# A change to a kernel

A Trainium2 kernel in raw Bass. Each change is traced through the code before it is run; then its result is given, and at the end why.

## The inputs

The reference program's inputs, by name, type and shape:

~~~text
x: float32 [32, 128, 128]
ctx_1024: float32 [32, 77, 128]
mask_BxS2_bk0: bool [32, 77]
L0_attn_w_qkv: float32 [384, 128]
L0_attn_w_out: float32 [128, 128]
L0_xattn_Wk: float32 [128, 128]
L0_xattn_Wv: float32 [128, 128]
L0_xattn_bv: float32 [128]
L0_xattn_Wq: float32 [128, 128]
L0_xattn_bq: float32 [128]
L0_xattn_Wo: float32 [128, 128]
L0_xattn_bo: float32 [128]
L0_ffn_router_kernel_DE: float32 [128, 8]
L0_ffn_kernel_gating_EDF: float32 [8, 128, 256]
L0_ffn_kernel_up_EDF: float32 [8, 128, 256]
L0_ffn_kernel_down_EFD: float32 [8, 256, 128]
L1_attn_P_q: float32 [16, 128, 64]
L1_attn_P_k: float32 [16, 128, 64]
L1_attn_P_v: float32 [16, 128, 64]
L1_attn_P_o: float32 [16, 128, 64]
L1_xattn_Wq: float32 [128, 128]
L1_xattn_bq: float32 [128]
L1_xattn_Wk: float32 [128, 128]
L1_xattn_bk: float32 [128]
L1_xattn_Wv: float32 [128, 128]
L1_xattn_bv: float32 [128]
L1_xattn_Wo: float32 [128, 128]
L1_xattn_bo: float32 [128]
L1_ffn_gate_w: float32 [128, 8]
L1_ffn_w1: float32 [8, 128, 512]
L1_ffn_b1: float32 [8, 512]
L1_ffn_w2: float32 [8, 512, 128]
L1_ffn_b2: float32 [8, 128]
L1_ffn_gamma: float32 [128]
L1_ffn_beta: float32 [128]
L2_attn_ln_g: float32 [128]
L2_attn_ln_b: float32 [128]
L2_attn_in_proj_w: float32 [512, 128]
L2_attn_conv_w: float32 [256, 1, 4]
L2_attn_conv_b: float32 [256]
L2_attn_x_proj_w: float32 [96, 256]
L2_attn_dt_proj_w: float32 [256, 64]
L2_attn_dt_proj_b: float32 [256]
L2_attn_A_log: float32 [256, 16]
L2_attn_D: float32 [256]
L2_attn_out_proj_w: float32 [128, 256]
L2_attn_dim_reduce_w: float32 [128, 256]
L2_attn_dim_reduce_b: float32 [128]
L2_attn_glu_w: float32 [256, 128]
L2_attn_glu_b: float32 [256]
L2_xattn_wq: float32 [128, 128]
L2_xattn_bq: float32 [128]
L2_xattn_wk: float32 [128, 128]
L2_xattn_bk: float32 [128]
L2_xattn_wv: float32 [128, 128]
L2_xattn_bv: float32 [128]
L2_xattn_wo: float32 [128, 128]
L2_xattn_bo: float32 [128]
L2_ffn_gate_w: float32 [128, 8]
L2_ffn_w0: float32 [128, 128]
L2_ffn_b0: float32 [128]
L2_ffn_w1: float32 [128, 128]
L2_ffn_b1: float32 [128]
L3_attn_Wq: float32 [128, 128]
L3_attn_bq: float32 [128]
L3_attn_Wk: float32 [128, 128]
L3_attn_bk: float32 [128]
L3_attn_Wv: float32 [128, 128]
L3_attn_bv: float32 [128]
L3_attn_Wo: float32 [128, 128]
L3_attn_bo: float32 [128]
L3_xattn_Wq: float32 [128, 128]
L3_xattn_Wkv: float32 [256, 128]
L3_xattn_Wout: float32 [128, 128]
L3_xattn_bout: float32 [128]
L3_ffn_w1: float32 [512, 128]
L3_ffn_conv_w: float32 [512, 1, 3]
L3_ffn_conv_b: float32 [512]
L3_ffn_w2: float32 [128, 512]
~~~

## The kernel

This version passes the check below. Parts that the changes do not touch are left out, as marked.

~~~python
from contextlib import ExitStack
import numpy as np
import concourse.bass as bass
from concourse import mybir
ALU = mybir.AluOpType
ACT = mybir.ActivationFunctionType
AX = mybir.AxisListType
F32 = mybir.dt.float32
BF16 = mybir.dt.bfloat16
U32 = mybir.dt.uint32
U8 = mybir.dt.uint8
B, T, D, C = 32, 128, 128, 77
NB = 4
STREAMS = 2
PASSES = B // (NB * STREAMS)
N = NB * T
NC_ = NB * C
H, DH = 16, 8
# ... lines 19 to 21 left out
DI, NS, DTR, DC = 256, 16, 64, 4
HID = 512
# ... lines 24 to 27 left out
PRE_D = 17
NESTED = ("L1f", "L2a")
LAST = 12
SCRATCH = 10304
ROWS = 128
USED = 72
# ... lines 34 to 49 left out
    half = DH // 2
# ... lines 51 to 54 left out
    return np.repeat(cos, H, axis=0), np.repeat(sin, H, axis=0)
def maximum_picker():
    out = np.zeros((128, H), np.float32)
    for part in range(3):
# ... lines 59 to 118 left out
    p["L3f"] = {"w1": w["L3_ffn_w1"].T, "conv": k_tiles(w["L3_ffn_conv_w"].reshape(HID, 3)),
                "convb": k_tiles(w["L3_ffn_conv_b"][:, None]), "w2": k_tiles(w["L3_ffn_w2"].T)}
# ... lines 121 to 133 left out
    def value(self, signal, name, i, ahead=0, by=1):
# ... lines 135 to 138 left out
SIGNALS = dict(
    mask="DVE: the masked keys' row of a stream",
    top="DVE: maxima of scores", top_p="Pool: a step of the maxima's parts", top_t="PE: transposed maxima",
# ... lines 142 to 148 stand in the diff
    scores="PE: scores", shift="DVE: a step of the softmax's shift", prob="ACT: exponentials",
    prob_d="DVE: masked products of the linear attention",
    turn="PE: transposed probabilities", turned="ACT: they are in SBUF", pv="PE: probabilities times values",
# ... lines 152 to 164 stand in the diff
    rb1="an odd pair of rows of B is on all partitions",
    wq="query parts are in DRAM", wk="key parts are in DRAM", wm="the masked keys' row is in DRAM",
    rq0="query stacks, heads 0 to 3", rq1="query stacks, heads 4 to 7",
# ... lines 168 to 173 left out
def declare(nc, ins, out, cols, rows, ctx):
    m = SharedNames()
    m.ins, m.out, m.cols, m.rows = ins, out, cols, rows
    def sb(name, shape, dt=F32):
        return ctx.enter_context(nc.sbuf_tensor("sb_" + name, shape, dt))
    m.W = {st: sb("weights_" + st, [128, width]) for st, (width, _) in cols.items()}
    m.brow3 = sb("bias_rows", [128, 128], BF16)
# ... lines 181 to 186 left out
    m.wsc = sb("wsc", [128, 8])
    m.carrier = sb("carrier", [128, 6])
    m.xin = [sb(f"xin{s}", [128, NB, D]) for s in range(STREAMS)]
    m.x = [sb(f"x{s}", [128, NB, D]) for s in range(STREAMS)]
    m.xn = [sb(f"xn{s}", [128, NB, D]) for s in range(STREAMS)]
    m.xT = [sb(f"xT{s}", [128, N]) for s in range(STREAMS)]
    m.ctxT = [sb(f"ctxT{s}", [128, NC_]) for s in range(STREAMS)]
    m.st = [sb(f"st{s}", [128, NB, 6]) for s in range(STREAMS)]
# ... lines 195 to 200 stand in the diff
    m.pick = sb("pick", [128, H], BF16)
    m.zerob = sb("zerob", [128, 128], BF16)
    m.topp = [sb(f"topp{s}", [128, ROWS], BF16) for s in range(STREAMS)]
    m.topT = [sb(f"topT{s}", [128, 2, T], BF16) for s in range(STREAMS)]
    def dram(name, n):
        return [nc.dram_tensor(f"{name}{s}", (ROWS, H, n), BF16, kind="Internal").ap() for s in range(STREAMS)]
    m.dq, m.dk = dram("query_parts", N), dram("key_parts", N)
    m.db = [nc.dram_tensor(f"state_rows{s}", [NS, N], F32, kind="Internal").ap() for s in range(STREAMS)]
    m.dkc, m.dkm = dram("context_key_parts", NC_), dram("masked_key_parts", NC_)
    m.bank = [[ctx.enter_context(nc.psum_tensor(f"bank{s}{k}", [128, 512], F32)) for k in range(4)]
              for s in range(STREAMS)]
    m.sem = [{name: ctx.enter_context(nc.semaphore(f"s_{name}{s}")) for name in [*SIGNALS, *LANDINGS]}
             for s in range(STREAMS)]
    m.s_w = {st: ctx.enter_context(nc.semaphore("s_w_" + st)) for st in cols}
    m.s_rows = ctx.enter_context(nc.semaphore("s_rows"))
    m.s_xin = [ctx.enter_context(nc.semaphore(f"s_xin{s}")) for s in range(STREAMS)]
    m.s_ctx = [ctx.enter_context(nc.semaphore(f"s_ctx{s}")) for s in range(STREAMS)]
    m.s_mask = [ctx.enter_context(nc.semaphore(f"s_mask_in{s}")) for s in range(STREAMS)]
    m.s_out = [ctx.enter_context(nc.semaphore(f"s_stored{s}")) for s in range(STREAMS)]
    m.s_pre_d = ctx.enter_context(nc.semaphore("s_pre_d"))
    m.s_pre_a = ctx.enter_context(nc.semaphore("s_pre_a"))
    m.s_pre_pe = ctx.enter_context(nc.semaphore("s_pre_pe"))
    m.s_pre_p = ctx.enter_context(nc.semaphore("s_pre_p"))
    m.s_fill = ctx.enter_context(nc.semaphore("s_fill"))
    return m
def cut(t, at, *shape):
    n = int(np.prod(shape))
    v = t[:, at:at + n]
    if len(shape) == 2:
        return v.rearrange("p (a b) -> p a b", b=shape[1])
    if len(shape) == 3:
        return v.rearrange("p (a b c) -> p a b c", b=shape[1], c=shape[2])
    return v
class Attention:
    def __init__(self, m, key):
        self.key, self.m = key, m
# ... lines 237 to 244 left out
        self.scale = float(self.dh) ** -0.5
# ... lines 246 to 250 left out
        self.early = [t for t, x in enumerate(self.tiles(0)) if self.ctx and x[0][0] in "kv"]
        tiles = self.tiles(0)
        self.main = [t for t in range(len(tiles)) if t not in self.early]
        self.before = 0.5 * len(self.main) + 1.2
    def time(self, tick):
        whole = self.before + self.period * self.blocks + 1
# ... lines 257 to 272 left out
    def w(self, name, lo=0, hi=None):
        at, width = self.col[name]
# ... lines 275 to 282 left out
        at = 8192 if self.wide else 4096
# ... lines 284 to 302 left out
    def tiles(self, block):
# ... lines 304 to 311 left out
        for n, dst in (("q", self.q), ("k", self.k)):
            bias = self.w(n + "b") if n + "b" in self.col else None
# ... lines 314 to 321 left out
        last = {}
# ... lines 323 to 339 left out
def attention_project_pe(pe, g, m, A, free, block, t):
# ... lines 341 to 343 left out
    bank = m.bank[s][k]
    g.wait_free(pe, free, s, k)
    src = m.ctxT[s] if kind[0] == "C" or (kind[0] == "V" and A.ctx) else m.xT[s]
# ... lines 347 to 356 left out
        last = pe.matmul(bank[:, 0:n], w, src[:, 0:n], start=True, stop=True)
    last.then_inc(*g.one("proj", (A.key, block, t)))
    free[s, k] = (A.taker(t, kind), (A.key, block, t))
# ... lines 360 to 365 left out
def attention_pe(pe, g, m, A, free):
# ... lines 367 to 375 left out
    def output(block):
# ... lines 377 to 389 left out
        free[s, 3] = ("x_upd", (A.key, block))
# ... lines 391 to 412 left out
        free[s, 2] = ("turned", (A.key, block, u))
# ... lines 414 to 423 left out
        free[s, 3] = ("norm", (A.key, block, u, "n"))
# ... lines 425 to 448 left out
def attention_project_act(act, g, m, A, block, t):
    s = g.s
    name, kind, _w, bias, dst = A.tiles(block)[t]
# ... lines 452 to 454 left out
    bank = m.bank[s][A.bank(t)]
# ... lines 456 to 459 left out
        for half in range(2):
# ... lines 461 to 484 left out
        act.activation(A.p(s, k), A.p(s, k), ACT.Exp, scale=A.scale)\
# ... lines 486 to 519 left out
        name, kind, _w, bias, dst = A.tiles(block)[t]
        me = (A.key, block, t)
        bank = m.bank[s][A.bank(t)]
# ... lines 523 to 602 left out
        self.key, self.m = key, m
# ... lines 604 to 610 left out
        self.scale = float(DH) ** -0.5
# ... lines 612 to 615 left out
        self.before = 7.0 if self.ctx else 10.0 if self.rotated else 9.0
        self.last = self.units + self.pv_lag + 2
        self.early = ["k", "v"] if self.ctx else []
        self.main = ["q"] if self.ctx else ["q", "qs", "k", "ks", "v"] if self.rotated else ["q", "k", "v"]
        self.bank = {}
# ... lines 621 to 654 left out
        at, width = self.col[name]
# ... lines 656 to 676 left out
        at = 8768 if name == "q" else 9536
        return cut(self.m.big[s], at, 768).bitcast(BF16)[:, 0:3 * n].rearrange("p (i n) -> p i n", n=n)
    def whole(self, s, name, k=0):
        return cut(self.m.big[s], (0 if name == "q" else 4096) + 512 * k, N if name == "q" else self.n)
# ... lines 681 to 698 left out
    bank = m.bank[s][k]
    src = m.ctxT[s] if A.ctx and name != "q" else m.xT[s]
# ... lines 701 to 708 left out
        free[s, k] = ("proj_a", (A.key, "v"))
    else:
        n = A.n if name[0] == "k" else N
        last = pe.matmul(bank[:, 0:n], A.w(name), src[:, 0:n], start=True, stop=True)
        free[s, k] = ("proj_d", (A.key, name, "turned" if A.rotated else "phi" if A.linear else "rest"))
# ... lines 714 to 732 left out
        bank = A.psum(s, ("scores", u))
# ... lines 734 to 750 left out
        bank = A.psum(s, ("shifted", u))
# ... lines 752 to 767 left out
        bank = m.bank[s][3]
# ... lines 769 to 776 left out
        free[s, 3] = ("heads", (A.key, u // 4))
# ... lines 778 to 784 left out
        free[s, k] = ("norm", (A.key, group, "n"))
# ... lines 786 to 792 left out
        free[s, k] = ("ctx_a", (A.key, 0, 0))
# ... lines 794 to 803 left out
        free[s, 3] = ("x_upd", (A.key, 0))
# ... lines 805 to 834 left out
    bank = m.bank[s][A.bank["v"]]
    act.activation(A.v(s)[:, :, :, 0:DH], bank[0:A.Tk, :].rearrange("p (b h d) -> p b h d", b=NB, d=DH), ACT.Copy)\
       .then_inc(*g.one("proj_a", (A.key, "v")))
def heads_high_act(act, g, m, A, name):
    s = g.s
    parts = A.parts(s, name)
    if A.linear or A.rotated:
# ... lines 842 to 845 left out
        ins = act.activation(parts[:, 0, :], A.whole(s, name), ACT.Copy)
    else:
        act.wait_ge(*g.at("proj", (A.key, name)))
        src = m.bank[s][A.bank[name]][:, 0:parts.shape[2]]
        if A.bias(name) is None:
            ins = act.activation(parts[:, 0, :], src, ACT.Copy)
        else:
            ins = act.activation(parts[:, 0, :], src, ACT.Identity, bias=A.bias(name))
# ... lines 854 to 867 left out
def heads_act(act, g, m, A):
# ... lines 869 to 879 left out
    def probabilities(u):
# ... lines 881 to 883 left out
        act.activation(A.pT(s, u).rearrange("p a b -> p (a b)"), A.psum(s, ("shifted", u))[0:A.Tk, :], ACT.Exp,
                       scale=A.scale).then_inc(*g.one("prob", (A.key, u)))
# ... lines 886 to 927 left out
def heads_rest_dve(dve, g, m, A, name):
    s = g.s
    parts = A.parts(s, name)
    dve.wait_ge(*g.at("proj_a", (A.key, name, "high")))
    if A.linear or A.rotated:
        ins = dve.tensor_tensor(A.whole(s, name), A.whole(s, name), parts[:, 0, :], ALU.subtract)
    else:
        src = m.bank[s][A.bank[name]][:, 0:parts.shape[2]]
        if A.bias(name) is None:
            ins = dve.tensor_tensor(A.whole(s, name), src, parts[:, 0, :], ALU.subtract)
        else:
            ins = dve.scalar_tensor_tensor(out=A.whole(s, name), in0=src, scalar=A.bias(name), in1=parts[:, 0, :],
# ... lines 940 to 943 left out
    parts = A.parts(s, name)
# ... lines 945 to 956 left out
def heads_dve(dve, g, m, A, base):
# ... lines 958 to 1003 left out
    def add():
        dve.wait_ge(*g.at("out", (A.key, 0)))
        src = m.x
        if base is m.xin:
            dve.wait_ge(*g.context_at())
            src = base
# ... lines 1010 to 1056 left out
        top, rest, parts, me = A.top(s, group), A.rest(s), m.topp[s], (A.key, group)
# ... lines 1058 to 1060 left out
        pool.tensor_tensor(parts[:, 0:H], top, m.const["ones"][:, 0:H], ALU.mult).then_inc(*g.one("top_p", me + ("high",)))
# ... lines 1062 to 1064 left out
        pool.tensor_tensor(parts[:, H:2 * H], rest, m.const["ones"][:, 0:H], ALU.mult).then_inc(*g.one("top_p", me + ("mid",)))
# ... lines 1066 to 1071 left out
    dst = A.dram(s, name)[0:USED].rearrange("(i j d) h n -> (d h) i j n", i=3, j=3)
# ... lines 1073 to 1105 left out
def norm_dve(dve, g, m, key, src, dst, made=None):
    s = g.s
    yield 0.0 if made is None else 0.02
    if made is not None:
        dve.wait_ge(*g.at("ln_xn", made))
# ... lines 1111 to 1115 left out
        last = dve.bn_stats(m.st[s][:, b, :], src[s][:, b, :])
# ... lines 1117 to 1120 left out
    for b in range(NB):
        last = dve.bn_aggr(m.mv[s][:, b, :], m.st[s][:, b, :])
    last.then_inc(*g.one("ln_aggr", key))
    yield 0.004 if made is None else 0.024
# ... lines 1125 to 1142 stand in the diff
    if key == "L3f":
        pe.wait_ge(*g.at("ff_d", "r3"))
    else:
        pe.wait_ge(*g.at("ln_xn", (key + "i" if key in NESTED else key)))
    g.wait_free(pe, free, s, 2)
    for b in range(NB):
        last = pe.transpose(m.bank[s][2][:, b * T:(b + 1) * T], src[s][:, b, :], m.const["ident"])
    last.then_inc(*g.one("ln_tr", key))
    free[s, 2] = ("ln_xT", key)
def turn_act(act, g, m, key, gain=None, shift=None):
# ... lines 1153 to 1155 left out
    if gain is None:
        act.activation(m.xT[s][:, :], m.bank[s][2][:, :], ACT.Copy).then_inc(*g.one("ln_xT", key))
# ... lines 1158 to 1160 left out
class Router:
    def __init__(self, m, key):
        self.m, self.key = m, key
        at = m.cols[key][1]["r"][0]
        self.w = m.W[key][:, at:at + E]
    def part(self, s, at, *shape):
        return cut(self.m.small[s], at, *shape)
# ... lines 1168 to 1175 left out
        last = pe.matmul(m.bank[s][3][:, E * b:E * b + E], m.xT[s][:, b * T:(b + 1) * T], R.w,
                         start=True, stop=True)
    last.then_inc(*g.one("rt_pe", R.key))
    free[s, 3] = ("rt_d", (R.key, "shift"))
# ... lines 1180 to 1224 left out
        last = dve.max(top(s)[:, b, :], p(s)[:, b, :])
# ... lines 1226 to 1230 left out
        last = dve.max_index(m.idx[s][:, b, :], top(s)[:, b, :], p(s)[:, b, :])
# ... lines 1232 to 1240 left out
        step("one", dve.tensor_scalar(a2(s), a1(s), 1.0, None, ALU.add))
# ... lines 1242 to 1283 left out
        self.m, self.key = m, key
# ... lines 1285 to 1289 left out
        at = self.col[name][0]
        return self.m.W[self.key][:, at + lo:at + hi]
    def h(self, s, e, f):
        return cut(self.m.big[s], 2048 * (e % 2) + 512 * f, N)
# ... lines 1294 to 1311 left out
        free[s, 0] = ("ff_a", (X.key, "cwT"))
# ... lines 1313 to 1319 left out
        free[s, 3] = ("dn_d", (X.key, "b2"))
# ... lines 1321 to 1409 left out
class Mamba:
    def __init__(self, m):
        self.m, self.key = m, "L2a"
        self.col = m.cols["L2a"][1]
    def w(self, name, lo=0, hi=None):
        at, width = self.col[name]
# ... lines 1416 to 1430 left out
    def y1(self, s):
        return cut(self.m.big[s], 5424, N)
    def h(self, s, k):
        return self.m.xn[s].rearrange("p b d -> p (b d)") if k == 3 else cut(self.m.big[s], 6448 + 512 * k, N)
    def rest(self, s):
        return cut(self.m.big[s], 5424, N)[0:96]
    def rows(self, s):
# ... lines 1438 to 1447 stand in the diff
        return self.h(s, 1)[0:DTR]
    def mo(self, s, way):
        return self.m.xT[s][:, :] if way == 0 else self.dl(s, 0)
    def at(self, way, part):
        return 0.06 + 0.45 * (way + part)
    def scan_at(self, way, n, part=0.0):
        return self.at(way, 0.15 + 0.8 * (n + part) / NS)
# ... lines 1455 to 1457 left out
def mamba_pe(pe, g, m, M, free):
    s = g.s
    for k in range(4):
        yield 0.05 + 0.001 * k
        pe.wait_ge(*g.at("ln_xT", "L2a"))
# ... lines 1463 to 1465 left out
        free[s, k] = ("mb_d", ("xi", k)) if k < 2 else ("mb_a", ("sz", k - 2))
    for way in range(2):
# ... lines 1468 to 1471 left out
        for half in range(2):
# ... lines 1473 to 1475 left out
        free[s, 0] = ("mb_d", ("rest", way))
        g.wait_free(pe, free, s, 1)
        for half in range(2):
# ... lines 1479 to 1481 left out
        free[s, 1] = ("mb_a", ("dtT", way))
        yield M.at(way, 0.05)
        pe.wait_ge(*g.at("mb_a", ("dtT", way)))
        for half in range(2):
# ... lines 1486 to 1490 left out
        def spread(n):
            row = n + NS
            if n == 0:
                pe.wait_ge(*g.at("mb_d", ("parts", way)))
# ... lines 1495 to 1501 stand in the diff
            yield M.scan_at(way, n, 0.6)
            pe.wait_ge(*g.at("sc_d", (way, n, "out", 0)))
# ... lines 1504 to 1510 left out
        free[s, 2] = ("mb_d", ("yd", way, 0))
        free[s, 3] = ("sc_d", (way, NS - 1, "scan", 1))
        yield M.at(way, 0.98)
        free[s, 0] = ("sc_d", (way, NS - 1, "scan", 0))
        g.wait_free(pe, free, s, 0)
        for half in range(2):
# ... lines 1517 to 1520 left out
        free[s, 0] = ("mb_a", ("mo", way))
# ... lines 1522 to 1524 left out
    for way in range(2):
        last = pe.matmul(m.bank[s][1][:, :], M.w("dim", 128 * way, 128 * way + 128), M.mo(s, way),
                         start=way == 0, stop=way == 1)
    last.then_inc(*g.one("mb_pe", "dim"))
    free[s, 1] = ("mb_a", "gelu")
    yield 0.975
    pe.wait_ge(*g.at("mb_a", "gelu"))
    row = m.rows["glu"]
    for pair in range(2):
        bank = m.bank[s][2 + pair]
# ... lines 1535 to 1544 left out
def mamba_act(act, g, m, M):
    s = g.s
    for half in range(2):
# ... lines 1548 to 1551 left out
    for way in range(2):
        for half in range(2):
# ... lines 1554 to 1558 left out
        act.activation(M.rows(s), m.bank[s][0][96:96 + NS, :], ACT.Copy).then_inc(*g.one("mb_a", ("rows", way)))
        act.wait_ge(*g.at("mb_pe", ("xdt", way)))
        act.activation(M.dtT(s), m.bank[s][1][0:DTR, :], ACT.Copy).then_inc(*g.one("mb_a", ("dtT", way)))
        for half in range(2):
# ... lines 1563 to 1566 left out
        for half in range(2):
# ... lines 1568 to 1571 left out
        for n in range(NS):
            for half in range(2):
# ... lines 1574 to 1577 left out
                else:
                    act.wait_ge(*g.at("sc_d", (way, n - 1, "scan", half)))
# ... lines 1580 to 1592 stand in the diff
    yield 0.967
    act.wait_ge(*g.at("mb_pe", "dim"))
    act.activation(M.u(s, 0), m.bank[s][1][:, :], ACT.Gelu, bias=M.w("dimb"))\
# ... lines 1596 to 1602 left out
def mamba_pool(pool, g, m, M):
    s = g.s
    yield 0.04
    for half in range(2):
        for at in (0, T + 3):
            last = pool.memset(M.xi(s, half)[:, :, at:at + 3], 0.0)
    last.then_inc(*g.one("proj_p", ("L2a", "pad")))
    for way in range(2):
        for n in range(NS):
            for half in range(2):
# ... lines 1613 to 1621 left out
                elif n >= 2:
                    pool.wait_ge(*g.at("sc_y1", (way, n - 2)))
                pool.tensor_tensor(M.h(s, 2 * (n % 2) + half), M.b_rows(s, n // 2)[:, n % 2, :], M.du(s, half), ALU.mult)\
                    .then_inc(*g.one("sc_in", (way, n, half)))
            if n >= 1:
                yield M.scan_at(way, n - 1, 1.2)
                mamba_sum(pool, g, M, way, n - 1)
        yield M.scan_at(way, NS - 1, 1.2)
# ... lines 1630 to 1645 stand in the diff
        yield M.at(way, 0.05)
        sp.wait_ge(*g.at("mb_a", ("rows", way)))
        sp.dma_start(m.db[s], M.rows(s)).then_inc(*g.landing("wb", way))
        for pair in range(NS // 2):
# ... lines 1650 to 1652 left out
            elif pair >= 2:
                yield M.scan_at(way, 2 * pair - 3, 0.1)
                sp.wait_ge(*g.at("sc_in", (way, 2 * pair - 3, 1)))
            sp.dma_start(M.b_rows(s, pair), m.db[s][None, 2 * pair:2 * pair + 2, :].to_broadcast([128, 2, N]))\
              .then_inc(*g.landing("rb%d" % (pair % 2), (way, pair)))
def mamba_dve(dve, g, m, M):
    s = g.s
    for half in range(2):
# ... lines 1661 to 1665 left out
    dve.wait_ge(*g.at("proj_p", ("L2a", "pad")))
    dve.tensor_tensor(m.x[s][:, :, :], m.x[s][:, :, :], m.xn[s][:, :, :], ALU.add)\
       .then_inc(*g.one("x_upd", ("L2a", "res")))
    for way in range(2):
        for j in range(DC):
            for half in range(2):
                yield M.at(way, 0.005 * j)
                at = j if way == 0 else 6 - j
                src = M.xi(s, half)[:, :, at:at + T]
                dst = M.timed(M.u(s, half), way)
                tap = M.w("conv", DC * half + j, DC * half + j + 1)
                if j == 0:
                    dve.wait_ge(*g.at("mb_d", ("xi", half)))
                    ins = dve.tensor_scalar(dst, src, tap, None, ALU.mult)
                else:
                    dve.wait_ge(*g.at("mb_d", ("conv", way, half, j - 1)))
                    ins = dve.scalar_tensor_tensor(out=dst, in0=src, scalar=tap, in1=dst,
# ... lines 1683 to 1727 left out
        for n in range(NS):
            for half in range(2):
                yield M.scan_at(way, n, 0.1 + 0.5 * half)
                if n == 0 and half == 0:
                    dve.wait_ge(*g.at("mb_d", ("parts", way)))
                    dve.memset(M.y1(s), 0.0).then_inc(*g.one("mb_d", ("clear", way)))
                dve.wait_ge(*g.at("sc_da", (way, n, half)))
                dve.wait_ge(*g.at("sc_in", (way, n, half)))
# ... lines 1736 to 1745 stand in the diff
        for half in range(2):
            yield M.at(way, 0.96)
            dve.wait_ge(*g.at("sc_in", (way, NS - 1, half)))
            dve.wait_ge(*g.at("sc_y" if half == 0 else "sc_y1", (way, NS - 1)))
            dve.scalar_tensor_tensor(out=M.timed(M.du(s, half), way),
# ... lines 1751 to 1753 left out
                                     op0=ALU.mult, op1=ALU.add).then_inc(*g.one("mb_d", ("yd", way, half)))
# ... lines 1755 to 1804 left out
class Quantised:
# ... lines 1806 to 1808 left out
    def w(self, name, lo=0, hi=None):
        at, width = self.col[name]
# ... lines 1811 to 1868 left out
def quantised_act(act, g, m, Q):
    s = g.s
    for j in range(4):
        yield 0.06 + 0.01 * j
        act.wait_ge(*g.at("ff_pe", ("h", j)))
        act.activation(Q.hp(s, j)[:, :, 1:T + 1], m.bank[s][j % 2][:, :].rearrange("p (b t) -> p b t", t=T),
                       ACT.Copy).then_inc(*g.one("ff_a", ("h", j)))
    for j in range(4):
        yield 0.16 + 0.06 * j
        act.wait_ge(*g.at("ff_d", ("conv", j, 2)))
        act.activation(Q.hs(s, j), Q.hs(s, j), ACT.Silu, bias=Q.w("convb", j, j + 1))\
           .then_inc(*g.one("ff_a", ("hs", j)))
    for b in range(NB):
        yield Q.time(b, 0.85)
        act.wait_ge(*g.at("ff_pe", ("back", b)))
        act.activation(Q.qT(s)[:, :, b * T:(b + 1) * T],
                       m.bank[s][2][:, :].bitcast(BF16)[:, 0:512].rearrange("p (j t) -> p j t", t=T),
                       ACT.Copy).then_inc(*g.one("ff_a", ("qT", b)))
def quantised_pool(pool, g, m, Q):
    s = g.s
    yield 0.04
# ... lines 1890 to 1896 stand in the diff
        last.then_inc(*g.one("ff_d", name))
    def after(name):
        dve.wait_ge(*g.at("ff_d", name))
    yield 0.02
    dve.wait_ge(*g.at("ln_xn", "L3f"))
# ... lines 1902 to 1931 left out
def quantised_dve(dve, g, m, Q):
    s = g.s
    for j in range(4):
        for tap in range(3):
            yield 0.12 + 0.06 * j + 0.01 * tap
# ... lines 1937 to 1943 stand in the diff
                ins = dve.scalar_tensor_tensor(out=Q.hs(s, j), in0=src, scalar=w, in1=Q.hs(s, j),
                                               op0=ALU.mult, op1=ALU.add)
            ins.then_inc(*g.one("ff_d", ("conv", j, tap)))
    for b in range(NB):
        def step(name, last):
            last.then_inc(*g.one("ff_d", (name, b)))
        def after(name):
            dve.wait_ge(*g.at("ff_d", (name, b)))
        yield Q.time(b, 0.0)
        dve.wait_ge(*g.at("ff_pe", ("tok", b)))
# ... lines 1954 to 1998 left out
    def start(self, i, ahead, before):
        self.i, self.ahead, self.before = i, ahead, before
        if before is None:
            self.made, self.free = {}, {}
    def at(self, signal, name):
        return self.m.sem[self.s][signal], self.numbers.value(signal, name, self.i, self.ahead)
    def one(self, signal, name):
        self.made[signal] = self.made.get(signal, 0) + 1
        self.numbers.count(signal, name, self.made[signal])
        return self.m.sem[self.s][signal], 1
# ... lines 2009 to 2021 left out
ORDER = ["L0a", "L0x", "L0f", "L1a", "L1x", "L1f", "L2a", "L2x", "L2f", "L3a", "L3x", "L3f"][:LAST]
# ... lines 2023 to 2027 left out
def in_turn(first, second):
    streams = [first, second]
    due = [next(st, None) for st in streams]
    while due != [None, None]:
        s = min((t, s) for s, t in enumerate(due) if t is not None)[1]
        due[s] = next(streams[s], None)
def last_step(m, key):
    if key in ("L0f", "L1f"):
        return "dn_d", (key, E - 1)
    if key == "L2f":
        return "dn_d", (key, 1)
    if key in ("L2a", "L3f"):
        return "x_upd", key
    return "x_upd", (key, 3 if key == "L1a" else 0)
def run_sublayers(engine, m, g, keys, i, ahead, sublayer, start=0.0):
# ... lines 2043 to 2075 stand in the diff
    A = {key: Attention(m, key) for key in ("L0x", "L1a")}
    S = {key: Heads(m, key) for key in HEADS}
    R = {key: Router(m, key) for key in ("L0f", "L1f", "L2f")}
    X = {key: Experts(m, key) for key in ("L0f", "L1f")}
    M = Mamba(m)
    Q = Quantised(m)
    at = m.cols["const"][1]
    m.const = {n: m.W["const"][:, a:a + width] for n, (a, width) in at.items()}
    inner = [t[:, :].rearrange("p (b d) -> p b d", d=D) for t in m.xT]
    quantised = [Q.xq(s) for s in range(STREAMS)]
    with nc.Block() as block:
        @block.tensor
        def _(pe):
            def sublayer(g, key):
                free = g.free
                pe.wait_ge(m.s_w[key], 16)
# ... lines 2092 to 2106 left out
                    yield from mamba_pe(pe, g, m, M, free)
                if key == "L2f":
                    yield from maps_pe(pe, g, m, free)
# ... lines 2110 to 2116 stand in the diff
                act.wait_ge(m.s_w[key], 16)
                if key in A:
# ... lines 2119 to 2125 stand in the diff
                    yield from turn_act(act, g, m, key)
                if key in A:
                    yield from attention_act(act, g, m, A[key])
# ... lines 2129 to 2135 left out
                    yield from mamba_act(act, g, m, M)
                if key == "L2f":
                    yield from maps_act(act, g, m)
# ... lines 2139 to 2145 stand in the diff
                dve.wait_ge(m.s_w[key], 16)
                base = m.xin if key == "L0a" else m.x
                if key in S:
# ... lines 2149 to 2163 left out
                    yield from mamba_dve(dve, g, m, M)
                if key == "L2f":
                    yield from maps_dve(dve, g, m)
# ... lines 2167 to 2173 stand in the diff
                yield from norm_pool(pool, g, m, key)
                if key in NESTED:
                    yield from norm_pool(pool, g, m, key + "i")
# ... lines 2177 to 2180 left out
                if key == "L2a":
                    yield from mamba_pool(pool, g, m, M)
# ... lines 2183 to 2189 stand in the diff
                lo = (i * STREAMS + s) * NB
                sp.dma_start(m.xin[s][:, :, :], m.ins["x"][lo:lo + NB].rearrange("b t d -> t b d"))\
                  .then_inc(m.s_xin[s], 16)
            def load_context(i, s):
# ... lines 2194 to 2209 stand in the diff
                    yield from heads_early_sp(sp, g, m, S[key])
                if key == "L0a" and number >= 1:
# ... lines 2212 to 2218 left out
                if key == "L0a" and number + 1 < PASSES:
                    yield 1.0
                    sp.wait_ge(*g.at("x_upd", ("L0a", 0)))
                    load_x(number + 1, s)
                if key == ORDER[-1]:
                    yield 1.0
                    lo = (number * STREAMS + s) * NB
# ... lines 2226 to 2233 stand in the diff
    with ExitStack() as ctx:
        m = declare(nc, ins, out, cols, rows, ctx)
        numbers = Numbers(known)
# ... lines 2237 to 2257 stand in the diff
    dve.tensor_tensor(m.sel3[0:32, :], ident[0:32, 0:32], ident[0:32, 32:64], ALU.add)
    dve.tensor_tensor(m.sel3[32:64, :], ident[32:64, 32:64], ident[32:64, 0:32], ALU.add)
    dve.tensor_tensor(m.sel3[64:96, :], ident[64:96, 64:96], ident[64:96, 0:32], ALU.add)
# ... lines 2261 to 2279 stand in the diff
    dve.wait_ge(m.s_pre_d, made + 2)
    made += 2
    for k in range(2):
        dve.tensor_scalar(w[k], w[k], m.wsc[:, 4 + k:5 + k], ROUND, ALU.mult, ALU.add).then_inc(m.s_pre_d, 1)
        dve.wait_ge(m.s_pre_d, made + 1)
        dve.tensor_scalar(w[k], w[k], ROUND, 1.0, ALU.subtract, ALU.min).then_inc(m.s_pre_d, 1)
        dve.wait_ge(m.s_pre_d, made + 2)
        if k == 0:
            dve.tensor_scalar(w[0], w[0], -1.0, m.wsc[:, 2:3], ALU.max, ALU.mult).then_inc(m.s_pre_d, 1)
# ... lines 2289 to 2328 stand in the diff
    w = {k: np.asarray(v) for k, v in inputs.items()}
    blocks = layouts(w)
# ... lines 2331 to 2350 left out
    for _ in range(2):
        nc = bacc.Bacc("TRN2", target_bir_lowering=False, num_devices=1)
        ins = {n: nc.dram_tensor(n, a.shape, U8 if n == "mask" else F32, kind="ExternalInput").ap()
# ... lines 2354 to 2358 left out
~~~

## The check

Each version is built for the chip and then run in the instruction-level simulator with its race detector on. The run must end, and the outputs must be finite and agree with the reference within bounds. A version can fail by a data race, a semaphore race, a deadlock, NaN or inf, wrong values, a read of memory that it has not written, or a refusal by the build. The simulator fills memory that was never written with NaN and refuses most reads of bytes that still belong to an earlier tile.

## Change 1, to the kernel above

~~~diff
--- before.py
+++ after.py
@@ -142,7 +142,8 @@
     top_a="ACT: they are in SBUF",
     heads="ACT: a group's unnormalised results are in SBUF", back="PE: they are transposed back",
     x_upd="DVE has updated the residual", ln_stat="DVE: statistics", ln_aggr="DVE: mean and variance",
-    ln_var="DVE: variance + eps", ln_rstd="Pool: reciprocal deviation", ln_xn="DVE: normalised tile",
+    ln_var="DVE: variance + eps", ln_rstd="Pool: reciprocal deviation",
+    ln_off="Pool: minus the mean in deviations", ln_xn="ACT: normalised tile",
     ln_tr="PE: transposed normalised tile", ln_xT="ACT: it is in SBUF",
     proj="PE: a projection is in PSUM", proj_a="ACT has taken a projection", proj_d="DVE has taken a projection",
     proj_p="Pool has finished a projection or cleared Mamba's edges",
@@ -152,13 +153,11 @@
     norm="DVE: a step of the normalisation", ctx_tr="PE: transposed heads", ctx_a="ACT: they are in SBUF",
     out="PE: output projection",
     rt_pe="PE: router", rt_d="DVE: router", rt_a="ACT: router",
-    ff_pe="PE: hidden tile or its parts", ff_a="ACT: hidden tile or its parts",
-    ff_d="DVE: hidden tile or its parts", dn_pe="PE: expert's output",
+    ff_pe="PE: hidden tile", ff_a="ACT: hidden tile", ff_d="DVE: hidden tile", dn_pe="PE: expert's output",
     dn_d="DVE: expert's output added",
     mb_pe="PE: Mamba", mb_a="ACT: Mamba", mb_d="DVE: Mamba",
     sc_bc="PE: a row of C on all partitions", sc_da="ACT: decay", sc_d="DVE: scan", sc_y="PE: state added to y",
-    sc_in="Pool: a state's input", sc_c="ACT: a row of C is in SBUF", sc_out="Pool: state times C",
-    sc_y1="Pool: state added to the second half's y",
+    sc_in="Pool: a state's input", sc_y1="Pool: state added to the second half's y",
 )
 LANDINGS = dict(
     wb="rows of B are in DRAM", rb0="an even pair of rows of B is on all partitions",
@@ -195,6 +194,8 @@
     m.mv = [sb(f"mv{s}", [128, NB, 2]) for s in range(STREAMS)]
     m.ve = [sb(f"ve{s}", [128, NB]) for s in range(STREAMS)]
     m.rs = [sb(f"rs{s}", [128, NB]) for s in range(STREAMS)]
+    m.nm = [sb(f"nm{s}", [128, NB]) for s in range(STREAMS)]
+    m.minus = sb("minus", [128, NB])
     m.small = [sb(f"small{s}", [128, 256]) for s in range(STREAMS)]
     m.idx = [sb(f"idx{s}", [128, NB, 8], U32) for s in range(STREAMS)]
     m.big = [sb(f"big{s}", [128, SCRATCH]) for s in range(STREAMS)]
@@ -1125,18 +1126,25 @@
     dve.wait_ge(*g.at("ln_aggr", key))
     dve.tensor_scalar(m.ve[s][:, :], m.mv[s][:, :, 1], EPS, None, ALU.add)\
        .then_inc(*g.one("ln_var", key))
-    yield 0.01 if made is None else 0.03
-    dve.wait_ge(*g.at("ln_rstd", key))
-    for b in range(NB):
-        last = dve.tensor_scalar(dst[s][:, b, :], src[s][:, b, :], m.mv[s][:, b, 0:1], m.rs[s][:, b:b + 1],
-                                 ALU.subtract, ALU.mult)
-    last.then_inc(*g.one("ln_xn", key))
 def norm_pool(pool, g, m, key):
     s = g.s
     yield 0.03 if key in (k + "i" for k in NESTED) else 0.01
+    pool.wait_ge(*g.at("ln_aggr", key))
+    pool.tensor_tensor(m.nm[s][:, :], m.mv[s][:, :, 0], m.minus[:, :], ALU.mult)
     pool.wait_ge(*g.at("ln_var", key))
     pool.tensor_tensor(m.rs[s][:, :], m.ve[s][:, :], m.const["neghalf"], ALU.pow)\
         .then_inc(*g.one("ln_rstd", key))
+    pool.wait_ge(*g.at("ln_rstd", key))
+    pool.tensor_tensor(m.nm[s][:, :], m.nm[s][:, :], m.rs[s][:, :], ALU.mult)\
+        .then_inc(*g.one("ln_off", key))
+def norm_act(act, g, m, key, src, dst, made=None):
+    s = g.s
+    yield 0.01 if made is None else 0.03
+    act.wait_ge(*g.at("ln_off", key))
+    for b in range(NB):
+        last = act.activation(dst[s][:, b, :], src[s][:, b, :], ACT.Identity, bias=m.nm[s][:, b:b + 1],
+                              scale=m.rs[s][:, b:b + 1])
+    last.then_inc(*g.one("ln_xn", key))
 def turn_pe(pe, g, m, key, src, free):
     s = g.s
     yield 0.04
@@ -1438,10 +1446,6 @@
         return self.h(s, 2)[96:96 + NS]
     def b_rows(self, s, pair):
         return cut(self.m.big[s], 8192 + 1024 * (pair % 2), 2, N)
-    def c_row(self, s):
-        return cut(self.m.big[s], 5936, N)
-    def on_pool(self, n):
-        return n % 2 != 1
     def mid(self, s):
         return cut(self.m.big[s], 5936, 256).bitcast(BF16)[0:96]
     def dtT(self, s):
@@ -1495,7 +1499,7 @@
             g.wait_free(pe, free, s, 1)
             pe.matmul(m.bank[s][1][:, :], m.sel3[0:96, row:row + 1].to_broadcast([96, 128]), M.parts(s),
                       start=True, stop=True).then_inc(*g.one("sc_bc", (way, n)))
-            free[s, 1] = ("sc_d", (way, n, "out", 0 if M.on_pool(n) else 1))
+            free[s, 1] = ("sc_d", (way, n, "out", 1))
         yield M.at(way, 0.13)
         spread(0)
         for n in range(NS):
@@ -1580,13 +1584,6 @@
                 act.activation(M.dA(s, half), M.dl(s, half), ACT.Exp,
                                scale=m.Aneg[:, NS * half + n:NS * half + n + 1])\
                    .then_inc(*g.one("sc_da", (way, n, half)))
-            if M.on_pool(n):
-                yield M.at(way, 0.135) if n == 0 else M.scan_at(way, n - 1, 1.15)
-                act.wait_ge(*g.at("sc_bc", (way, n)))
-                last = [k for k in range(n) if M.on_pool(k)][-1:]
-                if last:
-                    act.wait_ge(*g.at("sc_out", (way, last[0])))
-                act.activation(M.c_row(s), m.bank[s][1][:, :], ACT.Copy).then_inc(*g.one("sc_c", (way, n)))
         yield M.at(way, 0.99)
         act.wait_ge(*g.at("mb_pe", ("out", way)))
         act.activation(M.mo(s, way), m.bank[s][0][:, :], ACT.Copy).then_inc(*g.one("mb_a", ("mo", way)))
@@ -1630,16 +1627,9 @@
         mamba_sum(pool, g, M, way, NS - 1)
 def mamba_sum(pool, g, M, way, n):
     s = g.s
-    h = M.h(s, 2 * (n % 2) + 1)
-    if M.on_pool(n):
-        pool.wait_ge(*g.at("sc_c", (way, n)))
-        pool.wait_ge(*g.at("sc_d", (way, n, "scan", 1)))
-        pool.tensor_tensor(h, M.c_row(s), h, ALU.mult).then_inc(*g.one("sc_out", (way, n)))
-        pool.wait_ge(*g.at("sc_out", (way, n)))
-    else:
-        pool.wait_ge(*g.at("sc_d", (way, n, "out", 1)))
+    pool.wait_ge(*g.at("sc_d", (way, n, "out", 1)))
     pool.wait_ge(*g.at("mb_d", ("clear", way)) if n == 0 else g.at("sc_y1", (way, n - 1)))
-    pool.tensor_tensor(M.y1(s), M.y1(s), h, ALU.add).then_inc(*g.one("sc_y1", (way, n)))
+    pool.tensor_tensor(M.y1(s), M.y1(s), M.h(s, 2 * (n % 2) + 1), ALU.add).then_inc(*g.one("sc_y1", (way, n)))
 def mamba_sp(sp, g, m, M):
     s = g.s
     for way in range(2):
@@ -1736,10 +1726,8 @@
                 h = M.h(s, 2 * (n % 2) + half)
                 dve.tensor_tensor_scan(h, M.dA(s, half), h, 0.0, ALU.mult, ALU.add)\
                    .then_inc(*g.one("sc_d", (way, n, "scan", half)))
-                if half == 1 and M.on_pool(n):
-                    continue
                 yield M.scan_at(way, n, 0.35 + 0.5 * half)
-                dve.wait_ge(*(g.at("sc_c", (way, n)) if M.on_pool(n) else g.at("sc_bc", (way, n))))
+                dve.wait_ge(*g.at("sc_bc", (way, n)))
                 dve.wait_ge(*g.at("sc_d", (way, n, "scan", half)))
                 dve.tensor_tensor(h, m.bank[s][1][:, :], h, ALU.mult)\
                    .then_inc(*g.one("sc_d", (way, n, "out", half)))
@@ -1890,7 +1878,7 @@
     for j in range(4):
         for at in (0, T + 1):
             last = pool.memset(Q.hp(s, j)[:, :, at:at + 1], 0.0)
-    last.then_inc(*g.one("proj_p", ("L3f", "pad")))
+    last.then_inc(*g.one("proj_p", "pad"))
 def quantise_tokens_dve(dve, g, m, Q):
     s = g.s
     def step(name, last):
@@ -1937,7 +1925,7 @@
             src, w = Q.hp(s, j)[:, :, tap:tap + T], Q.w("conv", 3 * j + tap, 3 * j + tap + 1)
             if tap == 0:
                 dve.wait_ge(*g.at("ff_a", ("h", j)))
-                dve.wait_ge(*g.at("proj_p", ("L3f", "pad")))
+                dve.wait_ge(*g.at("proj_p", "pad"))
                 ins = dve.tensor_scalar(Q.hs(s, j), src, w, None, ALU.mult)
             else:
                 dve.wait_ge(*g.at("ff_d", ("conv", j, tap - 1)))
@@ -2043,33 +2031,24 @@
     now = start
     for key in keys:
         n = ORDER.index(key)
-        own = i
-        if not isinstance(i, int):
-            reg = engine.alloc_register()
-            engine.reg_mov(reg, i)
-            own = engine.snap(reg, min_val=0, max_val=PASSES - 2)
-        g.start(own, ahead, last_step(m, ORDER[n - 1]) if n else None)
+        g.start(i, ahead, last_step(m, ORDER[n - 1]) if n else None)
         for t in sublayer(g, key):
             now = max(now, start + (NORM_SPAN * t / 0.05 if t < 0.05 else
                                     NORM_SPAN + (SPAN[key] - NORM_SPAN) * (t - 0.05) / 0.95))
             yield now
         start += SPAN[key]
-def run_passes(engine, m, numbers, sublayer, unrolled=None):
+def run_passes(engine, m, numbers, sublayer, later):
     g = [Gauge(m, numbers, s) for s in range(STREAMS)]
     early, late = (ORDER[:CUT0], ORDER[CUT0:]), (ORDER[:CUT1], ORDER[CUT1:])
     def part(first, second, lead=0.0):
         in_turn(run_sublayers(engine, m, g[0], *first, sublayer, lead),
                 run_sublayers(engine, m, g[1], *second, sublayer))
-    part((early[0], 0, 0), ([], 0, 0))
+    in_turn(run_sublayers(engine, m, g[0], early[0], 0, 0, sublayer), later)
     def whole(i):
         part((early[1], i, 0), (late[0], i, 0), LEAD)
         part((early[0], i, 1), (late[1], i, 0))
-    if unrolled is not None:
-        for i in unrolled(PASSES - 1):
-            whole(i)
-    else:
-        with engine.Fori(0, PASSES - 1) as i:
-            whole(i)
+    for i in range(PASSES - 1):
+        whole(i)
     part((early[1], PASSES - 1, 0), (late[0], PASSES - 1, 0), LEAD)
     part(([], 0, 0), (late[1], PASSES - 1, 0))
 def write_program(nc, m, numbers):
@@ -2110,7 +2089,7 @@
                 if key == "L3f":
                     yield from quantised_pe(pe, g, m, Q, free)
             setup_pe(pe, m)
-            run_passes(pe, m, numbers, sublayer)
+            run_passes(pe, m, numbers, sublayer, later_pe(pe, m))
         @block.scalar
         def _(act):
             def sublayer(g, key):
@@ -2119,7 +2098,9 @@
                     yield from attention_early_act(act, g, m, A[key])
                 if key in S:
                     yield from heads_early_act(act, g, m, S[key])
+                yield from norm_act(act, g, m, key, m.xin if key == "L0a" else m.x, m.xn)
                 if key in NESTED:
+                    yield from norm_act(act, g, m, key + "i", m.xn, inner, made=key)
                     gain, shift = (m.W[key][:, a:a + 1] for a, _ in (m.cols[key][1]["g"], m.cols[key][1]["b"]))
                     yield from turn_act(act, g, m, key, gain, shift)
                 else:
@@ -2139,7 +2120,7 @@
                 if key == "L3f":
                     yield from quantised_act(act, g, m, Q)
             setup_act(act, m)
-            run_passes(act, m, numbers, sublayer)
+            run_passes(act, m, numbers, sublayer, later_act(act, m))
         @block.vector
         def _(dve):
             def sublayer(g, key):
@@ -2167,7 +2148,7 @@
                 if key == "L3f":
                     yield from quantised_dve(dve, g, m, Q)
             setup_dve(dve, m)
-            run_passes(dve, m, numbers, sublayer)
+            run_passes(dve, m, numbers, sublayer, later_dve(dve, m))
         @block.gpsimd
         def _(pool):
             def sublayer(g, key):
@@ -2183,7 +2164,7 @@
                 if key == "L3f":
                     yield from quantised_pool(pool, g, m, Q)
             setup_pool(pool, m)
-            run_passes(pool, m, numbers, sublayer)
+            run_passes(pool, m, numbers, sublayer, later_pool(pool, m))
         @block.sync
         def _(sp):
             def load_x(i, s):
@@ -2194,16 +2175,28 @@
                 lo = (i * STREAMS + s) * NB
                 sp.dma_start(m.ctxT[s][:, :], m.ins["ctxT"][:, lo * C:(lo + NB) * C]).then_inc(m.s_ctx[s], 16)
                 sp.dma_start(m.mask8[:, s, :], m.ins["mask"][:, lo * C:(lo + NB) * C]).then_inc(m.s_mask[s], 16)
-            sp.dma_start(m.W["const"][:, :], m.ins["w_const"]).then_inc(m.s_w["const"], 16)
+            def load_weights(key):
+                sp.dma_start(m.W[key][:, :], m.ins["w_" + key]).then_inc(m.s_w[key], 16)
+            def later_sp():
+                yield 45.0
+                load_weights("L0x")
+                load_weights("L0f")
+                load_weights("L1a")
+                load_weights("L1x")
+                load_weights("L3f")
+                fill_rest(sp, m)
+                for key in ("L2a", "L1f", "L2x", "L2f", "L3a", "L3x"):
+                    load_weights(key)
+                load_x(0, 1)
+                load_context(0, 1)
+                yield 300.0
+                sp.wait_ge(m.s_fill, 16 * FILLS)
+            load_weights("const")
+            load_x(0, 0)
+            load_weights("L0a")
             sp.dma_start(raw_bias_rows(m), m.ins["rows"]).then_inc(m.s_rows, 16)
-            for key in ("L3f", "L0a", "L2a"):
-                if key == "L0a":
-                    for s in range(STREAMS):
-                        load_x(0, s)
-                        load_context(0, s)
-                sp.dma_start(m.W[key][:, :], m.ins["w_" + key]).then_inc(m.s_w[key], 16)
-            for key in [key for key in m.W if key not in ("const", "L3f", "L0a", "L2a")]:
-                sp.dma_start(m.W[key][:, :], m.ins["w_" + key]).then_inc(m.s_w[key], 16)
+            load_context(0, 0)
+            fill_first(sp, m)
             def sublayer(g, key):
                 s, number = g.s, g.i + g.ahead
                 if key in S:
@@ -2226,8 +2219,7 @@
                     sp.wait_ge(*g.at(*last_step(m, key)))
                     sp.dma_start(m.out[lo:lo + NB].rearrange("b t d -> t b d"), m.x[s][:, :, :])\
                       .then_inc(m.s_out[s], 16)
-            setup_sp(sp, m)
-            run_passes(sp, m, numbers, sublayer, range)
+            run_passes(sp, m, numbers, sublayer, later_sp())
             for s in range(STREAMS):
                 sp.wait_ge(m.s_out[s], 16 * PASSES)
 def build(nc, ins, out, cols, rows, known):
@@ -2237,21 +2229,33 @@
         write_program(nc, m, numbers)
     return numbers.known
 def raw_bias_rows(m):
-    return cut(m.big[1], 0, 128)[0:96]
+    return cut(m.big[1], 8192, 128)[0:96]
+def zeros(m, width):
+    return cut(m.big[1], 0, H * width // 2).bitcast(BF16)[0:ROWS - USED].rearrange("p (h n) -> p h n", h=H)
+def ones_row(m):
+    return cut(m.big[1], 4096, H * N // 2).bitcast(BF16)[0:1].rearrange("p (h n) -> p h n", h=H)
 def setup_pe(pe, m):
     pe.wait_ge(m.s_w["const"], 16)
     pe.wait_ge(m.s_pre_d, 5)
-    pe.matmul(m.bank[0][0][:, 0:2], m.const["ones"], m.wsc[:, 0:2], start=True, stop=True).then_inc(m.s_pre_pe, 1)
+    pe.wait_ge(m.s_pre_p, 2)
+def later_pe(pe, m):
+    yield 200.0
+    pe.wait_ge(m.s_pre_d, 9)
+    pe.matmul(m.bank[1][0][:, 0:2], m.const["ones"], m.wsc[:, 0:2], start=True, stop=True).then_inc(m.s_pre_pe, 1)
+    yield 300.0
     pe.wait_ge(m.s_pre_d, PRE_D)
-    pe.wait_ge(m.s_pre_p, 3)
 def setup_act(act, m):
     act.wait_ge(m.s_w["const"], 16)
+    act.activation(ones_row(m), m.const["ones"][0:1, 0:1, None].to_broadcast([1, H, N]), ACT.Copy)\
+       .then_inc(m.s_pre_a, 1)
+def later_act(act, m):
+    yield 250.0
     act.wait_ge(m.s_w["L2a"], 16)
     at = m.cols["L2a"][1]["alog"][0]
     act.activation(m.Aneg[:, :], m.W["L2a"][:, at:at + 2 * NS], ACT.Exp).then_inc(m.s_pre_a, 1)
-    act.wait_ge(m.s_pre_a, 1)
+    act.wait_ge(m.s_pre_a, 2)
     act.activation(m.Aneg[:, :], m.Aneg[:, :], ACT.Copy, scale=-1.0).then_inc(m.s_pre_a, 1)
-    act.wait_ge(m.s_pre_a, 2)
+    act.wait_ge(m.s_pre_a, 3)
 def setup_dve(dve, m):
     dve.wait_ge(m.s_w["const"], 16)
     ident = m.const["ident"]
@@ -2261,19 +2265,33 @@
     dve.tensor_copy(m.causalb[:, :], m.const["causal"])
     dve.tensor_copy(m.pick[:, :], m.const["pick"])
     dve.tensor_copy(m.identb[:, :], ident).then_inc(m.s_pre_d, 1)
+    raw, parts = raw_bias_rows(m), m.brow3
+    mid = cut(m.big[1], 8320, 64).bitcast(BF16)[0:96]
+    dve.wait_ge(m.s_rows, 16)
+    dve.tensor_copy(parts[0:96, :], raw).then_inc(m.s_pre_d, 1)
+    dve.wait_ge(m.s_pre_d, 2)
+    dve.tensor_tensor(raw, raw, parts[0:96, :], ALU.subtract).then_inc(m.s_pre_d, 1)
+    dve.wait_ge(m.s_pre_d, 3)
+    dve.tensor_copy(mid, raw).then_inc(m.s_pre_d, 1)
+    dve.wait_ge(m.s_pre_d, 4)
+    dve.tensor_copy(parts[32:64, :], mid[32:64])
+    dve.tensor_tensor(parts[64:96, :], raw[64:96], mid[64:96], ALU.subtract).then_inc(m.s_pre_d, 1)
+def later_dve(dve, m):
+    yield 200.0
     dve.wait_ge(m.s_w["L3f"], 16)
     col = m.cols["L3f"][1]
     w = [m.W["L3f"][:, col[n][0]:col[n][0] + HID] for n in ("w1", "w2")]
-    made = 1
+    made = 5
     for k in range(2):
-        t = cut(m.big[0], 512 * k, HID)
+        t = cut(m.big[1], 8448 + 512 * k, HID)
         dve.scalar_tensor_tensor(out=t, in0=w[k], scalar=-1.0, in1=w[k], op0=ALU.mult, op1=ALU.max)\
            .then_inc(m.s_pre_d, 1)
         dve.wait_ge(m.s_pre_d, made + 1)
         dve.tensor_reduce(m.wsc[:, k:k + 1], t, AX.X, ALU.add).then_inc(m.s_pre_d, 1)
         made += 2
+    yield 220.0
     dve.wait_ge(m.s_pre_pe, 1)
-    dve.tensor_scalar(m.wsc[:, 2:4], m.bank[0][0][:, 0:2], 1.0 / (D * HID), 1e-5, ALU.mult, ALU.max)\
+    dve.tensor_scalar(m.wsc[:, 2:4], m.bank[1][0][:, 0:2], 1.0 / (D * HID), 1e-5, ALU.mult, ALU.max)\
        .then_inc(m.s_pre_d, 1)
     dve.wait_ge(m.s_pre_d, made + 1)
     dve.reciprocal(m.wsc[:, 4:6], m.wsc[:, 2:4]).then_inc(m.s_pre_d, 1)
@@ -2289,40 +2307,32 @@
         else:
             dve.tensor_scalar(m.w2t[:, :], w[1], -1.0, None, ALU.max).then_inc(m.s_pre_d, 1)
         made += 3
-    raw, parts = raw_bias_rows(m), m.brow3
-    mid = cut(m.big[1], 128, 64).bitcast(BF16)[0:96]
-    dve.wait_ge(m.s_rows, 16)
-    dve.tensor_copy(parts[0:96, :], raw).then_inc(m.s_pre_d, 1)
-    dve.wait_ge(m.s_pre_d, made + 1)
-    dve.tensor_tensor(raw, raw, parts[0:96, :], ALU.subtract).then_inc(m.s_pre_d, 1)
-    dve.wait_ge(m.s_pre_d, made + 2)
-    dve.tensor_copy(mid, raw).then_inc(m.s_pre_d, 1)
-    dve.wait_ge(m.s_pre_d, made + 3)
-    dve.tensor_copy(parts[32:64, :], mid[32:64])
-    dve.tensor_tensor(parts[64:96, :], raw[64:96], mid[64:96], ALU.subtract).then_inc(m.s_pre_d, 1)
-    assert made + 4 == PRE_D
-def filler(m, name):
-    return cut(m.big[1], 2048 if name == "q" else 2304, 256).bitcast(BF16)[0:ROWS - USED]
-def setup_sp(sp, m):
-    sp.wait_ge(m.s_pre_p, 3)
-    n = 0
-    for s in range(STREAMS):
-        for dst, name in ((m.dq[s], "q"), (m.dk[s], "k"), (m.dkc[s], "k"), (m.dkm[s], "k")):
-            width = dst.shape[2]
-            src = filler(m, name)[:, None, 0:width].to_broadcast([ROWS - USED, H, width])
-            sp.dma_start(dst[USED:ROWS], src).then_inc(m.s_fill, 16)
-            n += 16
-    sp.wait_ge(m.s_fill, n)
+    assert made == PRE_D
+FILLS = 10
+def fill_first(sp, m):
+    sp.wait_ge(m.s_pre_p, 1)
+    sp.dma_start(m.dk[0][USED:ROWS], zeros(m, N)).then_inc(m.s_fill, 16)
+    sp.dma_start(m.dq[0][USED + 1:ROWS], zeros(m, N)[1:]).then_inc(m.s_fill, 16)
+    sp.wait_ge(m.s_pre_a, 1)
+    sp.dma_start(m.dq[0][USED:USED + 1], ones_row(m)).then_inc(m.s_fill, 16)
+    sp.wait_ge(m.s_fill, 48)
+def fill_rest(sp, m):
+    for dst in (m.dkm[0], m.dkc[0], m.dk[1], m.dkm[1], m.dkc[1]):
+        sp.dma_start(dst[USED:ROWS], zeros(m, dst.shape[2])).then_inc(m.s_fill, 16)
+    sp.dma_start(m.dq[1][USED + 1:ROWS], zeros(m, N)[1:]).then_inc(m.s_fill, 16)
+    sp.dma_start(m.dq[1][USED:USED + 1], ones_row(m)).then_inc(m.s_fill, 16)
 def setup_pool(pool, m):
     pool.wait_ge(m.s_w["const"], 16)
-    pool.memset(filler(m, "k"), 0.0)
-    pool.memset(filler(m, "q"), 0.0).then_inc(m.s_pre_p, 1)
+    pool.memset(m.minus[:, :], -1.0)
+    pool.memset(cut(m.big[1], 0, 4096)[0:ROWS - USED], 0.0).then_inc(m.s_pre_p, 1)
     pool.wait_ge(m.s_pre_p, 1)
-    pool.memset(filler(m, "q")[0:1], 1.0).then_inc(m.s_pre_p, 1)
     pool.memset(m.zerob[:, :], 0.0)
     for s in range(STREAMS):
         last = pool.memset(m.topp[s][:, :], 0.0)
     last.then_inc(m.s_pre_p, 1)
+def later_pool(pool, m):
+    yield 50.0
+    pool.wait_ge(m.s_pre_p, 2)
 def kernel(**inputs):
     import concourse.bacc as bacc
     from concourse.bass_utils import run_bass_kernel_spmd
~~~

### Trace

1. The diff in order.
- SIGNALS: `ln_off` added, `sc_c` and `sc_out` removed, `ln_xn` moves to ACT.
- Tiles: `m.nm[s]` and `m.minus`, [128, 4] each.
- Normalisation: the DVE apply is gone; Pool makes `nm`; `norm_act` writes `dst`.
- Mamba: `c_row` and `on_pool` removed; DVE multiplies both halves by bank 1, Pool only adds to `y1`.
- Quantised: `("L3f", "pad")` becomes `"pad"`.
- `run_passes`: Python loop replaces `Fori`; a `later` generator runs beside stream 0's first part.
- SP: x, weights and contexts reordered, fills split 3 + 7.
- Setup: bias rows, zeros, ones and weight scratch move within `big[1]`; `s_pre_d`, `s_pre_p`, `s_pre_a` renumbered.

2. Does Pool read finished `nm`? The first product has no increment. The next Pool op, `pow`, increments `ln_rstd`, and Pool waits for it before `nm * rs`. Core k handles its own partitions in both ops, so no value crosses cores. The Trainium skill's GPSIMD page warns about a Pool read of partitions another core wrote; here the partitions are the same, and the wait follows an instruction later than the writer. `minus` is set in `setup_pool` before the zero memset, whose `s_pre_p` increment Pool waits for.

3. Can `nm`, `rs` or `mv` be overwritten while in use? In L2a, DVE's inner norm starts with `dve.wait_ge(*g.at("ln_xn", made))`. That comes from ACT, which waited `ln_off`, which follows every Pool read. The inner `ln_aggr` comes later, then Pool's rewrite. For the next key, `ln_xn` feeds the transpose, the projections and the residual update before its statistics. The loop closes.

4. Did any DVE reader rely on DVE having written `xn` itself? `m.x + m.xn` in `mamba_dve` follows the inner norm's `ln_xn` wait on the same queue. The quantiser waits `("ln_xn", "L3f")`, and `turn_pe` waits for the quantiser's `("ff_d", "r3")` there, for `ln_xn` in the other keys. The inner destination is `xT`: ACT writes it, PE transposes after `key + "i"`, and ACT overwrites it only after that transpose. ACT's `bias` and `scale` are both [128,1] operands, which the Trainium skill's ScalarE page allows.

5. Mamba, n = 0: PE puts row C0 into bank 1 and increments `sc_bc`; DVE scans half 0, waits `sc_bc` and `scan`, multiplies, then does the same for half 1. Pool waits `(way, 0, "out", 1)` and `clear`, then adds. n = 1 was already this path. `free[s, 1]` is now always `("out", 1)`, the last DVE read of bank 1, so spread(n+1) cannot overwrite it early. n = 15: Pool adds after `("out", 1)`, and the final DVE op waits `sc_y1`. Could PE's spread and DVE form a cycle? DVE's products for n need `sc_bc` n, scan, decay and input n; none needs row n+1. No cycle. ACT's removed waits served only `c_row`.

6. `"pad"` is renamed in both increment and wait. Every printed use of `sc_c` and `sc_out` is gone.

7. Unrolled passes: `g.start(i, ...)` gets i = 0, 1, 2, as SP already did through `range`; the register path is unused. Final pass 3 is unchanged. The largest wait counts visible, such as the `rb` landings (8 per pass, 128 counts), stay small.

8. `s_pre_d`: `identb` 1, bias rows 2, 3, 4, 5; `setup_pe` waits 5. `later_dve` starts at 5, and two reductions reach 9, which `later_pe` awaits. Scale and reciprocal give 11, two rounds of three give 17 = `PRE_D`. The PE matmul into `bank[1][0]` precedes any stream 1 work. DVE's t = 220 part waits `s_pre_pe`, and PE issues it at t = 200 after needing only 9. No cycle. `s_pre_a`: ones 1, exp 2, negation 3. `s_pre_p`: zeros 1, `topp` 2. All agree.

9. Regions of `big[1]` in words: zeros 0 to 4096 (16 * 512 / 2), ones 4096 to 8192, bias 8192 to 8320, `mid` 8320 to 8384, scratch 8448 to 9472, below 10304. None overlap. `zeros(m, N)[1:]` is 55 rows and `dst[73:128]` is 55. The narrower 308-wide view needs 2464 words, inside the memset. `fill_first` waits for zeros and ones before reading them. Fills: 3 then 7, total 160 = 16 * `FILLS`; both waits cover everything issued, so no partial count misleads.

10. Can SP's later work hang? At t = 45 it only issues DMAs; its t = 300 wait depends on DMAs already issued. Weight waits of L0x onwards are met once SP has passed L0a's steps, which need no L0x work. The generator is drained within the first part, so all weights get issued.

11. Are the seven late fills ordered against uses? SP's own later reads of `dk[1]` and `dq[1]` in stream 1 come after the wait for 160. But engines writing `big[1]` in stream 1's L0a see only `s_xin[1]` directly, and the Trainium skill's DMA page says DMAs on one queue are not completion-ordered. One path would go through SP's fill wait: a landing that SP issued after it and that stream 0 waited for in its first part. The load order, with L1x before `fill_rest` and L1f after, suggests L1x lies in that part, and its query and key landings would carry the order. `CUT0`, `SPAN` and the rows' consumers are left out. The same dependence covers `dkc[0]` and `dkm[0]`, needed by a context sublayer after t = 300. It stays open, without a printed contradiction.

12. Correction to step 7: step 7 settles wait values only; DMA reuse of `xin` also matters. `load_x(number + 1, s)` waits `x_upd` of L0a, which follows ACT's reading of `xin` through `ln_xn`, so the new reader is covered.

13. Weighing: counts, regions and cross-engine chains agree. The riskiest access is the late fills' read of `big[1]` against stream 1's first writes, closed by `sp.wait_ge(m.s_fill, 16 * FILLS)` if a later SP landing carries it. The forecast is a pass, with that reservation.

Verdict before the run: it passes the check (chance of passing: 69 in 100).

### Result

The version passed the check. It also gave the right result on a Trainium2 chip.

## Why change 1 passed

A near version failed with a data race:

~~~text
RaceCondition: Single-core race (core 0)
READ(sb_minus) without proper synchronization with prior op WRITE(sb_minus) which is Pool instruction #7, but this READ is only synchronized with Pool instructions through #4.
Prior Instruction I-45640 :  PL Memset out=[dt.float32@sb_minus_set:[[4, 128], [1, 4]]] mode=Const constant=3212836864 
Current Instruction I-45644 :  PL TensorTensor wait:S[s_ln_aggr0]>=1 out=[dt.float32@sb_nm0_set:[[4, 128], [1, 4]]] in=[dt.float32@sb_mv0_set:[[8, 128], [2, 4]], dt.float32@sb_minus_set:[[4, 128], [1, 4]]] op=AluOpType.mult 
~~~

From that version to this one:

~~~diff
--- before.py
+++ after.py
@@ -2324,7 +2324,8 @@
 def setup_pool(pool, m):
     pool.wait_ge(m.s_w["const"], 16)
+    pool.memset(m.minus[:, :], -1.0)
     pool.memset(cut(m.big[1], 0, 4096)[0:ROWS - USED], 0.0).then_inc(m.s_pre_p, 1)
+    pool.wait_ge(m.s_pre_p, 1)
     pool.memset(m.zerob[:, :], 0.0)
-    pool.memset(m.minus[:, :], -1.0)
     for s in range(STREAMS):
         last = pool.memset(m.topp[s][:, :], 0.0)
~~~

The place that could most easily have broken is the new constant `m.minus`, written once in `setup_pool` and read by Pool in the first `norm_pool`: `pool.tensor_tensor(m.nm[s][:, :], m.mv[s][:, :, 0], m.minus[:, :], ALU.mult)`. That read waits only for `ln_aggr`, a DVE signal.

What keeps it right is order plus one wait. `pool.memset(m.minus[:, :], -1.0)` stands before the zero memset that carries `.then_inc(m.s_pre_p, 1)`, and Pool then runs `pool.wait_ge(m.s_pre_p, 1)`.

In the near version the `minus` memset followed the increment, after `m.zerob`, and that wait was absent. The wait `pool.wait_ge(m.s_pre_p, 2)` stands in `later_pool`, behind `yield 50.0`, so it may come after the first normalisation. The message names the pair: the Memset of `sb_minus` is Pool instruction #7, and the TensorTensor waiting `s_ln_aggr0` is synchronised only through #4.

The rule comes from the message: a Pool read needs a wait or an explicit drain that covers the earlier Pool write, and program order does not count. The Trainium skill's GPSIMD page is narrower: it requires the wait where a different core wrote the partitions. Both operands here span the same 128 partitions, so by that page each core reads what it wrote. The near version on a chip: not run.

The trace in hindsight. The forecast was right. Step 2 decided it: it found the memset placed before the increment that Pool waits for. Its "no value crosses cores" is true, but by itself it does not satisfy the checker; the message flags such a same-partition pair, and here the wait closes it. The `nm` pair in step 2 is closed by the `ln_rstd` wait.

Step 9's sizes recount: 16 * 512 / 2 = 4096, 55 rows, 2464 words, 160 = 16 * 10. Step 8's counts 5, 9, 11, 17 hold. Step 1 has one slip, without effect on the forecast: the weight scratch does not move within `big[1]`, it moves there from `big[0]`, as the removed line `t = cut(m.big[0], 512 * k, HID)` shows.

Steps 10 and 11 rested on left-out lines (`CUT0`, `SPAN`, consumers), and step 11 guessed from load order. The pass settles the doubt about late fills for the simulator's schedule. Step 13 named those fills as riskiest and left out `minus`.

To carry over. When a change adds a constant that Pool sets once and later reads itself, check that its memset, or a later Pool compute instruction, carries an increment which Pool waits for ahead of the first read, or that an explicit drain stands between; the checker did not accept Pool program order.
